# A change to a kernel

A Trainium2 kernel in raw Bass. Each change is traced through the code before it is run; then its result is given, and at the end why.

## The inputs

From the reference program:

~~~python
kernel_name = 'mk_recurrent_d4_jaxref_r8_1a9fc9'
~~~

The reference program's inputs, by name, type and shape:

~~~text
L0_attn_x: float32 [8, 256, 128]
L0_attn_Wg: float32 [192, 128]
L0_attn_Wi: float32 [192, 128]
L0_attn_conv_w: float32 [192, 1, 4]
L0_attn_conv_b: float32 [192]
L0_attn_lru_Wi: float32 [192, 192]
L0_attn_lru_bi: float32 [192]
L0_attn_lru_Wg: float32 [192, 192]
L0_attn_lru_bg: float32 [192]
L0_attn_lam: float32 [192]
L0_attn_Wo: float32 [128, 192]
L0_ffn_weight_fp8: float32 [128, 128]
L0_ffn_bias: float32 [128]
L0_ffn_input_scale: float32 [1]
L0_ffn_weight_scale: float32 [1]
L1_attn_Wq: float32 [128, 128]
L1_attn_bq: float32 [128]
L1_attn_Wk: float32 [128, 128]
L1_attn_bk: float32 [128]
L1_attn_Wv: float32 [128, 128]
L1_attn_bv: float32 [128]
L1_attn_Wp: float32 [128, 128]
L1_attn_bp: float32 [128]
L1_ffn_gate_w: float32 [8, 128]
L1_ffn_w1: float32 [8, 256, 128]
L1_ffn_w2: float32 [8, 128, 256]
L1_ffn_w3: float32 [8, 256, 128]
L2_attn_Wq: float32 [128, 128]
L2_attn_bq: float32 [128]
L2_attn_Wk: float32 [128, 128]
L2_attn_bk: float32 [128]
L2_attn_Wv: float32 [128, 128]
L2_attn_bv: float32 [128]
L2_attn_Wo: float32 [128, 128]
L2_attn_bo: float32 [128]
L2_attn_rel_bias: float32 [32, 16]
L2_ffn_w_gate: int32 [384, 128]
L2_ffn_w_up: int32 [384, 128]
L2_ffn_w_down: int32 [128, 384]
L3_attn_W_in: float32 [128, 512]
L3_attn_conv_w: float32 [256, 4]
L3_attn_conv_b: float32 [256]
L3_attn_W_x: float32 [256, 48]
L3_attn_W_dt: float32 [16, 256]
L3_attn_b_dt: float32 [256]
L3_attn_A_log: float32 [256, 16]
L3_attn_D_param: float32 [256]
L3_attn_W_out: float32 [256, 128]
L3_ffn_hash_kernel: float32 [128, 8]
L3_ffn_expert_w1: float32 [8, 128, 512]
L3_ffn_expert_w2: float32 [8, 512, 128]
~~~

## The kernel

This version passes the check below. Parts that the changes do not touch are left out, as marked.

~~~python
from contextlib import ExitStack
import numpy as np
import concourse.bass as bass
from concourse import mybir
F32 = mybir.dt.float32
F16 = mybir.dt.float16
BF16 = mybir.dt.bfloat16
I32 = mybir.dt.int32
U32 = mybir.dt.uint32
ALU = mybir.AluOpType
ACT = mybir.ActivationFunctionType
AX_X = mybir.AxisListType.X
P = 128
BATCH, SEQ, DIM = 8, 256, 128
TOK = BATCH * SEQ
CH = 512
NCH = TOK // CH
NT = TOK // P
BPC = CH // SEQ
HB = 96
NHB = 2
TAPS = 4
# ... lines 23 to 26 left out
G4 = 4
HH = 4
DH = 8
STRIP = HH * DH
HEADS = G4 * HH
# ... lines 32 to 35 left out
WIN = SEQ + P
# ... lines 37 to 50 left out
EXPERTS = 8
# ... lines 52 to 55 left out
    at, out = 0, {}
# ... lines 57 to 65 left out
    def at(self, name, n):
        return self.sems[name], n + self.base.get(name, 0)
def build(nc, x_in, pack0, packc, pack1, pack1f, pack2, far_keys, spread, onehot, wint, pack3, ew1, ew2, out):
    C0, N0 = columns(PACK0)
    with ExitStack() as ctx:
        def sb(name, shape, dt=F32):
            return ctx.enter_context(nc.sbuf_tensor(name, shape, dt))
# ... lines 73 to 75 left out
        xn = sb("xn", [P, TOK])
# ... lines 77 to 88 left out
        arena = sb("arena", [P, 24576])
        def WC(name):
            a, n = CC[name]
            return wc[:, a:a + n]
        def WA(l, name):
            a, n = CA[name]
            return wa[:, a:a + n]
        def WF(name):
            a, n = C1F[name]
            return wf[:, a:a + n]
        ps = ctx.enter_context(nc.psum_tensor("ps", [P, 8, CH], F32))
# ... lines 100 to 102 left out
        ident, inv_dim, ones = W0("ident"), W0("inv_dim"), W0("ones")
# ... lines 104 to 132 left out
        ln_var = sem("ln_var")
        ln_log = sem("ln_log")
        centre_made = sem("centre_made")
        ln_rec = sem("ln_rec")
# ... lines 137 to 187 left out
        def norm_dve(dve, l, meanwhile=None):
# ... lines 189 to 193 left out
            for c in range(NCH):
                dve.wait_ge(ln_rec, NCH * l + c + 1)
                dve.tensor_tensor(chunk(xn, c), chunk(ln_rstd, c), ps[:, c, :], ALU.mult).then_inc(xn_ready, 1)
        def norm_act(act, l, meanwhile=None):
# ... lines 198 to 204 left out
            for c in range(NCH):
# ... lines 206 to 210 left out
                act.activation(chunk(ln_rstd, c), ps[:, VAR_BANK[c], :], ACT.Ln, bias=W0("eps5")).then_inc(ln_log, 1)
                act.wait_ge(ln_log, NCH * l + c + 1)
# ... lines 213 to 265 left out
        def l0_act(act):
            act.preload_act_table_set("gelu_and_others")
            for i, (c, k) in enumerate(UNITS0):
                act.wait_ge(u_ps, i + 1)
                act.activation(y0[:, k, c * CH:(c + 1) * CH], ps[0:HB, i % 4, :], ACT.Identity,
                               scale=W0("conv_w", HB)[:, (k + 1) * TAPS - 1:(k + 1) * TAPS], bias=W0("conv_b", HB)[:, k:k + 1]).then_inc(u_sb, 1)
                act.wait_ge(g_ps, i + 1)
                act.activation(geluT[:, k, c * CH:(c + 1) * CH], ps[0:HB, VAR_BANK[i % 4], :], ACT.Gelu).then_inc(gelu_done, 1)
            def sigmoids(i):
# ... lines 275 to 277 left out
                act.activation(ig[:, k, c * CH:(c + 1) * CH], ps[0:HB, b, :], ACT.Sigmoid,
                               bias=W0("lru_bi", HB)[:, k:k + 1]).then_inc(sig_done, 1)
                act.wait_ge(gates_ps, 2 * i + 2)
                act.activation(al[:, k, c * CH:(c + 1) * CH], ps[0:HB, b + 1, :], ACT.Sigmoid,
                               bias=W0("lru_bg", HB)[:, k:k + 1]).then_inc(sig_done, 1)
            for hf in range(2):
                for i in range(4 * hf, 4 * hf + 4):
                    sigmoids(i)
                    if hf == 0:
# ... lines 287 to 290 left out
                        if i == 3:
                            sel.then_inc(sel_done, 1)
# ... lines 293 to 297 left out
                for k in range(NHB):
                    act.wait_ge(alpha_sq, 2 * hf + k + 1)
                    act.activation(half0(beta, hf, k), half0(beta, hf, k), ACT.Sqrt, bias=W0("one_eps6", HB), scale=-1.0).then_inc(beta_done, 1)
            act.wait_ge(q8_consts, 3)
            for c in range(NCH):
                act.wait_ge(f_ps, c + 1)
                act.activation(chunk(gate, c), ps[:, c, :], ACT.Silu, bias=W0("w8_bias"), scale=sws[:, :]).then_inc(gate_done, 1)
            binarize_act(act, ASEMS[0])
        def constants_dve(dve):
            dve.wait_ge(rest_in, 64)
            dve.tensor_copy(ident16[:, :], ident).then_inc(sel_done, 1)
# ... lines 309 to 352 left out
        def l0_dve(dve):
            step = lambda ins: dve_step(dve, ins)
            for i, (c, k) in enumerate(UNITS0):
# ... lines 356 to 358 left out
                for j in (2, 1, 0):
                    d = TAPS - 1 - j
                    ins = dve.scalar_tensor_tensor(yv[:, :, d:], uv[:, :, 0:SEQ - d], W0("conv_w", HB)[:, k * TAPS + j:k * TAPS + j + 1],
                                                   yv[:, :, d:], ALU.mult, ALU.add)
                    step(ins) if j else ins.then_inc(conv, 1)
# ... lines 364 to 400 left out
        sel_done = sem("sel_done")
        o = 0
        v_sb = take(TOK).rearrange("p (t c) -> p t c", c=P)
        q_st = take(G4 * TOK // 2).bitcast(F16).rearrange("p (g n) -> p g n", g=G4)
        k_st = take(G4 * TOK // 2).bitcast(F16).rearrange("p (g n) -> p g n", g=G4)
        k_pat = take(CH // 2).bitcast(F16)
        rep_sel = take(4 * CH // 2).bitcast(F16).rearrange("p (x n) -> p x n", x=4)
        halves = [take(CH // 2).bitcast(F16) for _ in range(8)]
        hi_f, lo_f = halves[0:4], halves[4:8]
        wo2 = take(2 * P).rearrange("p (j n) -> p j n", j=2)
        sel_den = take(STRIP)
        shift16 = take(P)
        row_max = [take(STRIP).rearrange("p (b g h) -> p b g h", b=2, g=G4) for _ in range(2)]
        neg_max = take(2 * G4 * P // 2).bitcast(F16).rearrange("p (b g c) -> p b g c", b=2, g=G4)
        q_b = [take(G4 * SEQ // 2).bitcast(F16).rearrange("p (g n) -> p g n", g=G4) for _ in range(2)]
        v_b = [take(2 * HEADS * 32).rearrange("p (k h c) -> p k h c", k=2, h=HEADS) for _ in range(2)]
        probs = [take(HH * 2 * SEQ).rearrange("p (h k n) -> p h k n", h=HH, k=2) for _ in range(2)]
        o_sb = take(2 * SEQ).rearrange("p (j n) -> p j n", j=2)
# ... lines 419 to 424 stand in the diff
        band16 = sb("band16", [P, 2, HEADS, BAND], F16)
        wint_sb = sb("wint", [P, 3 * HID2 * P], I32)
        w2f = wint_sb[:, :].bitcast(F32)
        ident16 = sb("ident16", [P, P], F16)
        spread16 = sb("spread16", [P, G4 * P], F16)
        bias_q = wf[:, 0:HEADS * WIN].rearrange("p (h n) -> p h n", h=HEADS)
        near32 = x_rows.rearrange("p t d -> p (t d)")[:, 0:HEADS * P].rearrange("p (h n) -> p h n", n=P)
        near16 = band16[:, :, :, :].rearrange("p j h n -> p (j h n)")[:, 0:HEADS * P].rearrange("p (h n) -> p h n", n=P)
        twice = x_rows.rearrange("p t d -> p (t d)")[:, HEADS * P:HEADS * P + P // 4].bitcast(F16)
        onehot_sb = probs[0].rearrange("p h k n -> p (h k n)")[0:BUCKETS, 0:2 * DIST]
        rows_sb = probs[1].rearrange("p h k n -> p (h k n)")[0:HEADS, 0:2 * DIST]
        b_far = sb("b_far", [P, 2, HEADS])
        base_row = sb("base_row", [P, 1])
# ... lines 438 to 441 left out
        neg_maxes = [neg_max, xq[:, 0:2 * G4 * P].bitcast(F16).rearrange("p (b g c) -> p b g c", b=2, g=G4)]
        wait_here = sb("wait_here", [1, 3])
        def pair(n):
            return ps[:, 2 * n:2 * n + 2, :].rearrange("p b n -> p (b n)")
# ... lines 446 to 449 left out
        UNITS = 8
# ... lines 451 to 456 left out
        def steps_of(l):
# ... lines 458 to 462 left out
                    if l == 1:
                        steps += [u + (b,) for u in EXTRA.get((b, kind, i), [])]
                        if (kind, i) == ("S2", 4) and 0 <= b < BATCH:
                            steps.append(("WB", b, b))
                        if (kind, i) == ("S2", 6) and 0 <= b < BATCH - 1:
                            steps.append(("WH", b + 1, b))
# ... lines 469 to 476 stand in the diff
                return MOE.at("ct_sb", 1)
            if kind == "XT":
                return MOE.at("xt_sb", i + 1)
            name, n = {"S1": ("ttr" if per > 1 else "s1_done", (b + 1) * (UNITS * per) + (i + 1) * per),
                       "S2": ("s2_done", b * UNITS + (i + 1)), "MT": ("mt_done", b + 1)}[kind]
            return A.at(name, n)
        def wait_pair(pe, A, l, use):
            n = RINGS[l].index(use) - 3
            if n >= 0:
# ... lines 486 to 494 stand in the diff
                       "s2_ps": UNITS * BATCH, "s2_done": UNITS * BATCH, "pv_done": G4 * BATCH, "o_done": BATCH,
                       "d_ps": BATCH, "d_done": BATCH, "r_ps": BATCH, "r_done": BATCH, "y_ps": BATCH, "y_done": BATCH}
        KPAT_ZEROED, SEL_MADE, ALL_ZEROED = 1, 10, 16
        attn_sems = {n: sem("attn_" + n) for n in ATTN_COUNTS}
        ASEMS = [Counted(attn_sems, {}), Counted(attn_sems, ATTN_COUNTS)]
        k_rows = sem("k_rows")
        oh_in, rows_ps, rows_ready, rows_out, tabs_in = (sem(n) for n in ("oh_in", "rows_ps", "rows_ready", "rows_out", "tabs_in"))
        band_ready = sem("band_ready")
        w2_in, w2_ready, wa2_in = sem("w2_in"), sem("w2_ready"), sem("wa2_in")
        def xn_wait(eng, l, c=NCH - 1):
            eng.wait_ge(xn_ready, NCH * l + c + 1)
        def attn_pe(pe, l, A):
            w = l - 1
            if l == 1:
# ... lines 509 to 566 stand in the diff
                        pe.wait_ge(*A.at("v_zeroed", ALL_ZEROED + 4))
                    if kind in IN_PAIR:
                        wait_pair(pe, A, l, (kind, i, b))
                        out_ = PAIRS[l][(kind, i, b)]
                    if kind == "CT":
                        pe.wait_ge(*MOE.at("tri_in", 16))
                        pe.wait_ge(*MOE.at("comb", 2))
                        for j, w_ in enumerate((tri1, ones)):
                            mm = pe.matmul(out_[:, j * CH:j * CH + NT * EXPERTS + 1], w_, both, start=True, stop=True)
                        mm.then_inc(MOE["ct_ps"], 1)
                    elif kind == "XT":
# ... lines 578 to 581 left out
                    elif kind == "MT":
# ... lines 583 to 585 left out
                        if l == 1:
                            pe.wait_ge(*A.at("s1_done", (b + 1) * UNITS))
# ... lines 588 to 602 left out
                    elif kind == "R":
                        pe.wait_ge(*A.at("d_done", b))
                        for n in range(4):
                            if l == 1:
                                mm = pe.matmul(ONE[:, n * P:(n + 1) * P], spread32[:, n * P:(n + 1) * P], rec_t, start=True, stop=True)
                                continue
                            pe.matmul(ONE[:, n * P:(n + 1) * P], spread16[:, n * P:(n + 1) * P], rec_hi, start=True, stop=False)
                            mm = pe.matmul(ONE[:, n * P:(n + 1) * P], spread16[:, n * P:(n + 1) * P], rec_lo, start=False, stop=True)
                        mm.then_inc(A["r_ps"], 1)
                    elif kind == "Y":
                        pe.wait_ge(*A.at("r_done", b))
                        for j in range(2):
# ... lines 615 to 628 stand in the diff
                        g, pr = i // 2, i % 2
                        for kb in range(2):
                            for j in range(2):
                                h = slice((2 * pr + j) * STRIP, (2 * pr + j + 1) * STRIP)
                                a = (2 * j + kb) * SEQ
                                mm = pe.matmul(out_[:, a:a + SEQ], k_st[h, g, b * SEQ + kb * P:b * SEQ + (kb + 1) * P], q_b[par][h, g, :],
                                               start=(l == 1 or kb == 0), stop=True, skip_group_check=(l == 2 and kb == 1))
                        if l == 2:
                            blocks = [out_[:, j * CH:(j + 1) * CH].rearrange("p (x n) -> p x n", n=P // 2) for j in range(2)]
                            tables = [near16[:, g * HH + 2 * pr + j, :] for j in range(2)]
                            twofold = lambda t: t.unsqueeze(1).broadcast_to([P, 2, t.shape[-1]])
                            for j in range(2):
                                full = out_[0:P // 2, j * CH:(j + 1) * CH].rearrange("p (x n) -> p x n", n=P)
# ... lines 642 to 645 left out
                    elif kind in ("PV", "PVL"):
                        bp, pp = (b, par) if kind == "PV" else (b - 1, 1 - par)
                        pe.wait_ge(*A.at("s2_done", bp * UNITS + (2 * i + 2)))
# ... lines 649 to 652 left out
                        for kb in range(2):
                            for h in range(HH):
                                mm = pe.matmul(ps[32 * h:32 * h + 32, 6, (i // 2) * SEQ:(i // 2 + 1) * SEQ],
                                               v_b[pp][:, kb, i * HH + h, :], probs[i % 2][:, h, kb, :],
                                               start=(i % 2 == 0 and kb == 0), stop=(i % 2 == 1 and kb == 1))
                        mm.then_inc(A["pv_done"], 1)
        def attn_act(act, l, A):
            w = l - 1
            if l == 2:
                xn_wait(act, 2)
                act.activation(x16[:, :, 0, :], xn[:, :].rearrange("p (c n) -> p c n", c=NCH), ACT.Copy).then_inc(rows_ready, 1)
            act.wait_ge(*A.at("bq_done", 1))
            def high(n):
                c, kind = PROJ[n]
                act.wait_ge(*A.at("proj_ps", n + 1))
                if n >= 4:
# ... lines 669 to 697 stand in the diff
                act.activation(w_hi, w_part(0), ACT.Copy, scale=W_UP).then_inc(MOE["w_hi"], 1)
            for kind, i, b in STEPS[l]:
                    par = b % 2
                    if kind == "MT":
                        act.wait_ge(*A.at("mt_ps", b + 1))
                        act.activation(q_b[par][:, :, :].rearrange("p g n -> p (g n)"), PAIRS[l][("MT", 0, b)], ACT.Copy).then_inc(A["mt_done"], 1)
                    elif kind == "O":
                        act.wait_ge(*A.at("pv_done", b * 4))
                        act.activation(o_sb[:, :, :].rearrange("p j n -> p (j n)"), ps[:, 6, :], ACT.Copy).then_inc(A["o_done"], 1)
                    elif kind == "Y":
                        act.wait_ge(*A.at("y_ps", b))
                        act.activation(s_sb[:, (b - 1) * SEQ:b * SEQ], ONE[:, 0:SEQ], ACT.Identity,
                                       bias=WA(w, "bo")).then_inc(A["y_done"], 1)
                    elif kind == "S2":
                        g, pr = i // 2, i % 2
                        act.wait_ge(*A.at("s2_ps", b * UNITS + (i + 1)))
                        if 4 * b + g >= 2:
                            act.wait_ge(*A.at("pv_done", b * 4 + (g - 1)))
                        act.activation(probs[g % 2][:, 2 * pr:2 * pr + 2, :, :].rearrange("p h k n -> p (h k n)"),
                                       PAIRS[l][("S2", i, b)], ACT.Exp).then_inc(A["s2_done"], 1)
                    elif kind == "CT":
                        act.wait_ge(*MOE.at("ct_ps", 1))
                        act.activation(counts1, PAIRS[l][(kind, i, b)].rearrange("p (j n) -> p j n", j=2)[:, :, 0:NT * EXPERTS + 1],
                                       ACT.Copy).then_inc(MOE["ct_sb"], 1)
                    elif kind == "XT":
                        act.wait_ge(*MOE.at("xt_ps", i + 1))
                        act.activation(x_rows[:, i * NT // 2:(i + 1) * NT // 2, 0:P], PAIRS[l][(kind, i, b)].rearrange("p (t d) -> p t d", d=P),
                                       ACT.Copy).then_inc(MOE["xt_sb"], 1)
                    elif kind == "WH":
                        act.wait_ge(*MOE.at("w_back", i))
                        act.activation(w_hi, w_part(i), ACT.Copy, scale=W_UP).then_inc(MOE["w_hi"], 1)
                    elif kind == "WB":
                        act.wait_ge(*MOE.at("w_lo", 2 * i + 1))
                        act.activation(w_home(i, 0), w_hi.rearrange("p (e n) -> p e n", e=2), ACT.Copy).then_inc(MOE["w_back"], 1)
        ttr_outs = [ttr_out, xq[:, 0:HH * SEQ].rearrange("p (h n) -> p h n", h=HH)]
        def attn_dve(dve, l, A):
# ... lines 734 to 738 left out
            dve.tensor_scalar(bq_s, WA(w, "bq"), QK_SCALE, None, ALU.mult).then_inc(A["bq_done"], 1)
            dve.tensor_scalar(WA(w, "Wq"), WA(w, "Wq"), QK_SCALE, None, ALU.mult).then_inc(A["bq_done"], 1)
# ... lines 741 to 745 left out
            if l == 2:
                dve.wait_ge(rows_out, 32)
                step(dve.tensor_copy(b_far[:, 0, :], bias_q[:, :, WIN - 1]))
                step(dve.tensor_scalar(b_far[:, 1, :], bias_q[:, :, WIN - 1], WC("far_rows"), None, ALU.mult))
                step(dve.tensor_copy(b_hi16[:, :, :], b_far[:, :, :]))
                step(dve.tensor_tensor(b_far[:, :, :], b_far[:, :, :], b_hi16[:, :, :], ALU.subtract))
                rows = neg_max[:, 1, :, :].rearrange("p g (h r) -> p g h r", r=STRIP)
                for k in range(2):
                    step(dve.tensor_copy(rows[:, :, :, 1 + 2 * k], b_hi16[:, k, :].rearrange("p (g h) -> p g h", g=G4)))
                    ins = dve.tensor_copy(rows[:, :, :, 2 + 2 * k], b_far[:, k, :].rearrange("p (g h) -> p g h", g=G4))
                    step(ins) if k == 0 else ins.then_inc(band_ready, 1)
            def low(n):
                c, kind = PROJ[n]
# ... lines 759 to 795 stand in the diff
                    par = b % 2
                    if kind == "RC":
                        dve.wait_ge(*MOE.at("m_in", 1))
                        dve.reciprocal(sums1, sums1).then_inc(MOE["rc"], 1)
                    elif kind == "TE":
                        route1_tiles(dve)
                    elif kind == "DD":
                        dve.wait_ge(*A.at("d_ps", b))
                        if l == 1:
                            dve.reciprocal(rec_t, ONE[:, 0:P]).then_inc(A["d_done"], 1)
                            continue
# ... lines 807 to 809 left out
                        dve.wait_ge(*A.at("rec_step", b * 2))
                        dve.tensor_tensor(rec_lo, rec_t, rec_hi, ALU.subtract).then_inc(A["d_done"], 1)
                    elif kind == "RR":
                        dve.wait_ge(*A.at("r_ps", b))
                        dve.tensor_tensor(o_sb.rearrange("p j n -> p (j n)"), o_sb.rearrange("p j n -> p (j n)"), ONE,
                                          ALU.mult).then_inc(A["r_done"], 1)
                    elif kind == "NM":
# ... lines 817 to 842 stand in the diff
            def step(ins):
                made[0] += 1
                ins.then_inc(A["v_zeroed"], 1)
            step(pool.memset(k_pat, 0.0))
            step(pool.memset(rep_sel, 0.0))
            step(pool.memset(shift16, 0.0))
            pool.wait_ge(sel_done, 1)
            pool.wait_ge(*A.at("v_zeroed", 3))
            step(pool.tensor_copy(shift16[:, 2 * DH:], ident[:, 0:P - 2 * DH]))
            channels = ident16[:, :].rearrange("p (h c) -> p h c", c=DH)
            for x, at in ((0, 1), (0, 3), (1, 2), (2, 1), (2, 2), (3, 3)):
                step(pool.tensor_copy(rep_sel[:, x, :].rearrange("p (h c) -> p h c", c=STRIP)[:, :, at * DH:(at + 1) * DH], channels))
# ... lines 855 to 857 left out
            pool.wait_ge(*A.at("v_zeroed", made[0]))
# ... lines 859 to 863 left out
            if l == 2:
                pool.wait_ge(rows_ready, 2)
                pool.tensor_tensor(x16[:, :, 1, :], xn[:, :].rearrange("p (c n) -> p c n", c=NCH), x16[:, :, 0, :],
                                   ALU.subtract).then_inc(A["v_zeroed"], 1)
                pool.tensor_tensor(twice, ident16[:, 0:P // 2], ident16[:, P // 2:], ALU.add).then_inc(A["v_zeroed"], 1)
                pool.wait_ge(*A.at("v_zeroed", ALL_ZEROED + 2))
                for i in range(2):
                    heads = slice(i * HEADS // 2, (i + 1) * HEADS // 2)
                    low = near16[P // 2:, heads, :]
                    pool.wait_ge(rows_ready, 3 + i)
                    pool.tensor_tensor(low, near32[P // 2:, heads, ::-1], low, ALU.subtract).then_inc(A["v_zeroed"], 1)
                pool.wait_ge(*A.at("v_zeroed", ALL_ZEROED + 4))
            pool.wait_ge(*A.at("v_done", 4))
            for b in range(-1, BATCH + 1):
                par = b % 2
                if exists("S1", b):
# ... lines 880 to 883 left out
                    for o2 in range(2):
                        ins = pool.tensor_copy(dst[:, :, o2, :, 2 * DH * o2:2 * DH * o2 + DH],
                                               src[:, :, o2, :].rearrange("p j (h c) -> p j h c", c=DH))
                    ins.then_inc(A["vb_done"], 1)
                if l == 2 and b == 1:
                    pool.wait_ge(w2_ready, 1)
                    pool.tensor_copy(w16_2[:, 0, :], w2f[:, 0:2 * HID2 * P]).then_inc(A["v_zeroed"], 1)
                    pool.wait_ge(*A.at("v_zeroed", ALL_ZEROED + 5))
                    pool.tensor_tensor(w16_2[:, 1, :], w2f[:, 0:2 * HID2 * P], w16_2[:, 0, :], ALU.subtract).then_inc(A["v_zeroed"], 1)
# ... lines 893 to 931 left out
        rt, rt1 = route_tables(take_band)
# ... lines 933 to 952 left out
        def top1(dve, step, n, rt, rt1):
            lg, code, s2 = rt["lg"], rt["code"], rt["s2"]
# ... lines 955 to 970 left out
        R1 = {n: sem("route1_" + n) for n in ("lg_ps", "lg_sb", "exp_in", "exp_done", "comb", "ct_sb", "m_in", "placed", "scat",
# ... lines 972 to 974 left out
        MOE = Counted(dict(R1, w_hi=conv, w_lo=gates_ps, w_back=sig_done, chain=h_step, ct_ps=rest_in, tri_in=w0_in,
# ... lines 976 to 978 left out
                           acc=ffn_sems["acc_done"], u=R1["lg_ps"], ut_ps=R1["lg_sb"], ut=R1["exp_in"], d=R1["exp_done"], eo=R1["comb"],
# ... lines 980 to 982 left out
        F2 = Counted(ffn_sems, {"h1_ps": N1, "h1_done": N1, "h3_ps": N1, "u_done": N1, "down": N1, "acc_done": NCH})
# ... lines 984 to 994 left out
        def ffn_pe(pe, F, U, w2):
# ... lines 996 to 1000 left out
            pe.sem_inc(F["down"], 2)
            for c in range(NCH):
                def down(j):
                    pe.wait_ge(*F.at("u_done", c * U + (j + 3)))
                    if j == 0:
                        pe.wait_ge(*F.at("acc_done", c + 1))
                    pe.matmul(ps[:, 6, :], w2(j), f_u[(j + c) % 2], start=(j == 0), stop=(j == U - 1)).then_inc(F["down"], 1)
                for j in range(U):
                    b = (j + c) % 2
                    pe.wait_ge(*F.at("h1_done", c * U + (j + 1)))
                    up(b, j, c).then_inc(F["h1_ps"], 1)
                    pe.wait_ge(*F.at("u_done", c * U + (j + 1)))
                    up(2 + b, U + j, c).then_inc(F["h3_ps"], 1)
# ... lines 1014 to 1017 left out
        def ffn_act(act, F, U):
            act.sem_inc(F["h1_done"], 2)
            act.sem_inc(F["acc_done"], 1)
            for c in range(NCH):
                for j in range(U):
                    b = (j + c) % 2
                    act.wait_ge(*F.at("h1_ps", c * U + (j + 1)))
                    act.wait_ge(*F.at("u_done", c * U + (j + 1)))
                    act.activation(f_act[b], ps[:, b, :], ACT.Silu, scale=1 / W_DQ).then_inc(F["h1_done"], 1)
                act.wait_ge(*F.at("down", c * U + (U + 2)))
                act.activation(chunk(gate, c), ps[:, 6, :], ACT.Silu).then_inc(F["acc_done"], 1)
        def ffn_dve(dve, F, U, chunk_done):
            dve.sem_inc(F["u_done"], 2)
            for c in range(NCH):
                for j in range(U):
                    b = (j + c) % 2
                    dve.wait_ge(*F.at("h1_done", c * U + (j + 3)))
                    dve.wait_ge(*F.at("h3_ps", c * U + (j + 1)))
                    dve.wait_ge(*F.at("down", c * U + (j + 1)))
                    dve.tensor_tensor(f_u[b], f_act[b], ps[:, 2 + b, :], ALU.mult).then_inc(F["u_done"], 1)
# ... lines 1038 to 1043 left out
        def route1_choose(dve, n):
            step = lambda ins: dve_step(dve, ins)
            if n == 1:
                dve.wait_ge(*MOE.at("lg_sb", 1))
            top1(dve, step, n, rt, rt1)
            if n == 2:
                dve.tensor_tensor(rt["e1"], over_e(rt1["t1"]), rt["lg"], ALU.subtract).then_inc(MOE["exp_in"], 1)
                dve.tensor_tensor(rt["e2"], over_e(rt1["t2"]), rt["s2"], ALU.subtract).then_inc(MOE["exp_in"], 1)
# ... lines 1052 to 1056 left out
        def route1_near(dve):
            step = lambda ins: dve_step(dve, ins)
            lg, s2 = rt["lg"], rt["s2"]
# ... lines 1060 to 1083 left out
        def route1_sums(pool):
            step = route1_step(pool)
            for k, near in enumerate((rt["diff"], rt["code"])):
# ... lines 1087 to 1091 left out
                ins = fold(step, pool, sums1[:, k, :], rt["s2"])
# ... lines 1093 to 1095 left out
        def route1_totals(pool):
# ... lines 1097 to 1099 left out
            for n, d in enumerate((1, 2, 4, 8)):
                to = runs1[n % 2]
# ... lines 1102 to 1108 left out
            for n, d in enumerate((1, 2, 4)):
                end, to = ends_of(n), ends_of(n + 1)
# ... lines 1111 to 1113 left out
            for d in (1, 2, 4, 8, 16, 32):
                n = min(d, N1P - d)
                ins = pool.tensor_scalar(number1[:, d:d + n], number1[:, 0:n], float(d), None, ALU.add)
# ... lines 1117 to 1161 left out
        def moe_pe(pe):
# ... lines 1163 to 1177 left out
            def up(j):
# ... lines 1179 to 1187 left out
                to = ps[:, j % 3, :]
# ... lines 1189 to 1231 left out
        def moe_act(act):
            def high(j):
                if j < N1:
                    act.wait_ge(*MOE.at("xp", j + 1))
                    if j >= 2:
                        act.wait_ge(*MOE.at("h", j - 1))
                    act.activation(x16h[j % 2], ps[:, 3 + j % 2, 0:P], ACT.Copy).then_inc(MOE["xhi"], 1)
# ... lines 1239 to 1260 left out
        def moe_dve(dve):
# ... lines 1262 to 1266 left out
            def low(j):
                if j < N1:
                    dve.wait_ge(*MOE.at("xhi", j + 1))
                    dve.tensor_tensor(x16l[j % 2], ps[:, 3 + j % 2, 0:P], x16h[j % 2], ALU.subtract).then_inc(MOE["xlo"], 1)
# ... lines 1271 to 1366 left out
        exp_in = [nc.dram_tensor(f"exp_in{k}", (SLOTS, ROW), F32, kind="Internal").ap() for k in range(2)]
# ... lines 1368 to 1380 left out
        S3 = {n: sem("m_" + n) for n in (
# ... lines 1382 to 1586 left out
        def l3_act(act):
# ... lines 1588 to 1590 left out
            def unshifted_tap(bank, n, c, k):
                act.wait_ge(M["in_ps"], n)
                act.activation(dt3[:, k, c * CH:(c + 1) * CH], ps[:, bank, :], ACT.Identity,
                               scale=W3("conv_w3")[:, (k + 1) * TAPS - 1:(k + 1) * TAPS],
                               bias=W3("conv_b3")[:, k:k + 1]).then_inc(M["tap3"], 1)
# ... lines 1596 to 1610 left out
            def size_dt(bank, n, c, k):
                act.wait_ge(M["dt_ps"], n)
                act.activation(sp3[:, k, c * CH:(c + 1) * CH], ps[:, bank, :], ACT.Abs,
                               bias=W3("b_dt")[:, k:k + 1]).then_inc(M["abs"], 1)
                act.activation(dt3[:, k, c * CH:(c + 1) * CH], ps[:, bank, :], ACT.Relu,
                               bias=W3("b_dt")[:, k:k + 1]).then_inc(M["plus"], 1)
# ... lines 1617 to 1739 left out
        def l3_dve(dve):
# ... lines 1741 to 1746 left out
            for k in range(NB):
                ins = dve.tensor_scalar(dD[:, k, :], ident, W3("D3")[:, k:k + 1], None, ALU.mult)
# ... lines 1749 to 1759 left out
            step(dve.tensor_copy(r3["lg"], ps[:, 4, 0:NT * E3].rearrange("p (t e) -> p t e", t=NT)))
# ... lines 1761 to 1766 left out
            def taps(bank, c, k):
# ... lines 1768 to 1770 left out
                for j in (2, 1, 0):
                    d = TAPS - 1 - j
                    ins = dve.scalar_tensor_tensor(yv[:, :, d:], uv[:, :, 0:SEQ - d], W3("conv_w3")[:, k * TAPS + j:k * TAPS + j + 1],
# ... lines 1774 to 1837 left out
            for i in range(NTL):
# ... lines 1839 to 1843 left out
                if i == UP_SLOT:
                    for h in range(2):
                        dve.wait_ge(*ROWS3.at("xe_in%d" % h, 32))
                    for k in range(2):
                        ids = xe[k][:, :, P]
                        step(dve.tensor_scalar(slot[:, k, :], ids, 0.0, 2.0 * TOK, ALU.is_equal, ALU.mult))
                        ins = dve.scalar_tensor_tensor(idx_g[:, k, :], ids, -1.0, slot[:, k, :], ALU.add, ALU.add)
# ... lines 1851 to 2116 left out
def _attention_parts(d, prefix, weights, biases, out_major):
    wq, wk, wv, wo = (d[prefix + n].T if out_major else d[prefix + n] for n in weights)
    bq, bk, bv, bo = (d[prefix + n] for n in biases)
    ob = np.zeros((HH, 32, G4, P), np.float32)
    ob[:, 0:DH] = wo.reshape(G4, HH, DH, P).transpose(1, 2, 0, 3)
    return {"Wq": wq, "Wk": wk, "Wv": wv, "Wo": ob.reshape(P, G4, P), "bq": bq[:, None], "bk": bk[:, None],
            "bv": np.broadcast_to(np.tile(bv, G4), (P, G4 * P)), "bo": bo[:, None]}
# ... lines 2124 to 2201 left out
~~~

## The check

Each version is built for the chip and then run in the instruction-level simulator with its race detector on. The run must end, and the outputs must be finite and agree with the reference within bounds. A version can fail by a data race, a semaphore race, a deadlock, NaN or inf, wrong values, a read of memory that it has not written, or a refusal by the build. The simulator fills memory that was never written with NaN and refuses most reads of bytes that still belong to an earlier tile.

## Change 1, to the kernel above

~~~diff
--- before.py
+++ after.py
@@ -419,6 +419,7 @@
         rec_t = take(P)
         rec_hi, rec_lo = (take(P // 2).bitcast(F16) for _ in range(2))
         bq_s = sb("bq_s", [P, 1])[:, :]
+        k_ones = sb("k_ones", [P, 1])[:, :]
         XROW = P + 2
         x_rows = take(NT * XROW).rearrange("p (t d) -> p t d", d=XROW)
         assert o <= 24576
@@ -469,8 +470,11 @@
             return steps
         STEPS = {l: steps_of(l) for l in (1, 2)}
         IN_PAIR = ("S1", "S2", "MT", "CT", "XT")
-        RINGS = {l: [u for u in STEPS[l] if u[0] in IN_PAIR] for l in (1, 2)}
+        FIRST = pair(1)
+        RINGS = {l: [u for u in STEPS[l] if u[0] in IN_PAIR and not (u[0] == "S1" and u[2] < 0)] for l in (1, 2)}
         PAIRS = {l: {u: pair(n % 3) for n, u in enumerate(RINGS[l])} for l in (1, 2)}
+        for l in (1, 2):
+            PAIRS[l].update({("S1", i, -1): FIRST for i in range(UNITS)})
         def released(A, kind, i, b):
             per = HH if A is ASEMS[1] else 1
             if kind == "CT":
@@ -486,9 +490,22 @@
                 pe.wait_ge(*released(A, *RINGS[l][n]))
         PROJ = [(c, kind) for c in range(NCH) for kind in "qk"]
         NREP = len(PROJ) * G4
+        PREPARE = '''D0 D1 LG R0 R1 R2 R3 R4 R5 R6 R7 D2 D3 WO V0 T1 R8 R9 F0 R10 R11 R12 F1 R13 R14 R15 F2 D4 D5 V1 T2 R16 R17 F3 R18 R19 R20 F4
+                     R21 R22 R23 F5 D6 D7 V2 V3 T3 R24 R25 F6 R26 R27 R28 F7 R29 R30 R31'''
+        PREPARE = [(u.rstrip("0123456789"), int("0" + u.lstrip("DLGRWOVFT"))) for u in PREPARE.split()]
+        PREPARE = {l: [u for u in PREPARE if l == 1 or u[0] not in ("LG", "T")] for l in (1, 2)}
+        IN_BANK = {l: [u for u in PREPARE[l] if u[0] in ("LG", "R", "WO", "V")] for l in (1, 2)}
+        BANKS = {l: {u: 4 + r % 4 for r, u in enumerate(IN_BANK[l])} for l in (1, 2)}
+        def by_act(l, m):
+            return m % 2 == 0 or (l == 1 and m // 2 % 2 == 1)
+        def evicted(A, m):
+            l = 1 if A is ASEMS[0] else 2
+            same = [n for n in range(m + 1) if by_act(l, n) == by_act(l, m)]
+            return A.at("rep_act" if by_act(l, m) else "rep_dve", len(same) + (1 if l == 1 and by_act(l, m) else 0))
+        N_ACT = len([m for m in range(NREP) if by_act(1, m)])
         ATTN_COUNTS = {"w_abs": 2, "w_mean": 1, "w_bin": 1 + G4, "bq_done": 2,
                        "proj_ps": len(PROJ), "proj_hi": len(PROJ), "proj_lo": len(PROJ),
-                       "rep_ps": NREP, "rep_act": NREP // 2, "rep_dve": NREP // 2,
+                       "rep_ps": NREP, "rep_act": N_ACT + 1, "rep_dve": NREP - N_ACT,
                        "v_ps": 4, "v_done": 4, "v_zeroed": 16, "zeroed": 1, "rec_step": 0, "wo_ps": 1, "wo_done": 3,
                        "nm_done": 0, "vb_done": BATCH, "mt_ps": BATCH, "mt_done": BATCH,
                        "s1_ps": UNITS * BATCH, "s1_done": UNITS * BATCH, "ttr": 0,
@@ -509,58 +526,84 @@
                 pe.wait_ge(A["w_bin"], 1 + G4)
             xn_wait(pe, l)
             pe.wait_ge(*A.at("bq_done", 2))
+            def scores(to, i, b):
+                g, pr = i // 2, i % 2
+                for qb in range(2):
+                    for j in range(2):
+                        h = slice((2 * pr + j) * STRIP, (2 * pr + j + 1) * STRIP)
+                        a = (2 * j + qb) * SEQ
+                        mm = pe.matmul(to[:, a:a + SEQ], q_st[h, g, (b + 1) * SEQ + qb * P:(b + 1) * SEQ + (qb + 1) * P],
+                                       k_st[h, g, (b + 1) * SEQ:(b + 2) * SEQ], start=True, stop=True)
+                mm.then_inc(A["s1_ps"], 1)
             def dense(n):
                 c, kind = PROJ[n]
                 xn_wait(pe, l, c if l == 1 else NCH - 1)
                 if n >= 2:
                     pe.wait_ge(*A.at("proj_lo", n - 1))
                 pe.matmul(ps[:, n % 2, :], WA(w, "W" + kind), chunk(xn, c), start=True, stop=True).then_inc(A["proj_ps"], 1)
-            dense(0)
-            dense(1)
-            if l == 2:
-                pe.wait_ge(rows_ready, 1)
-            if l == 1:
-                for t in range(NT):
-                    mm = pe.matmul(ps[:, 2, t * EXPERTS:(t + 1) * EXPERTS], xn[:, t * P:(t + 1) * P], WF("gate_w"),
-                                   start=True, stop=True)
-                mm.then_inc(MOE["lg_ps"], 1)
-            for t in range(NT):
-                mm = pe.matmul(ps[:, 4 + t // 4, (t % 4) * P:(t % 4 + 1) * P], xn[:, t * P:(t + 1) * P], WA(w, "Wv"),
-                               start=True, stop=True)
-                if t % 4 == 3:
+            def wait_bank(r):
+                kind, n = IN_BANK[l][r]
+                if kind == "LG":
+                    pe.wait_ge(*MOE.at("lg_sb", 1))
+                elif kind == "WO":
+                    pe.wait_ge(*A.at("wo_done", 3))
+                elif kind == "V":
+                    pe.wait_ge(*A.at("v_done", n + 1))
+                else:
+                    pe.wait_ge(*evicted(A, n))
+            for kind, n in PREPARE[l]:
+                if kind in ("LG", "R", "WO", "V"):
+                    bank = BANKS[l][(kind, n)]
+                    r = IN_BANK[l].index((kind, n))
+                    if r >= 4:
+                        wait_bank(r - 4)
+                if kind == "D":
+                    dense(n)
+                    if l == 2 and n == 1:
+                        pe.wait_ge(rows_ready, 1)
+                elif kind == "LG":
+                    for t in range(NT):
+                        mm = pe.matmul(ps[:, bank, t * EXPERTS:(t + 1) * EXPERTS], xn[:, t * P:(t + 1) * P], WF("gate_w"),
+                                       start=True, stop=True)
+                    mm.then_inc(MOE["lg_ps"], 1)
+                elif kind == "V":
+                    for t in range(4 * n, 4 * n + 4):
+                        mm = pe.matmul(ps[:, bank, (t % 4) * P:(t % 4 + 1) * P], xn[:, t * P:(t + 1) * P], WA(w, "Wv"),
+                                       start=True, stop=True)
                     mm.then_inc(A["v_ps"], 1)
-            pe.wait_ge(sel_done, 2)
-            pe.wait_ge(*A.at("v_zeroed", SEL_MADE))
-            for j in range(2):
-                pe.matmul(ps[:, 3, j * P:(j + 1) * P], ident, WA(w, "Wo")[:, 2 * j * P:(2 * j + 1) * P], start=True, stop=False)
-                pe.matmul(ps[:, 3, j * P:(j + 1) * P], shift16, WA(w, "Wo")[:, (2 * j + 1) * P:(2 * j + 2) * P], start=False, stop=True)
-            pe.matmul(ps[:, 3, 2 * P:2 * P + STRIP], shift16, WC("sel_sum"), start=True, stop=True).then_inc(A["wo_ps"], 1)
-            dense(2)
-            dense(3)
-            if l == 1:
-                pe.wait_ge(*MOE.at("lg_sb", 1))
-            for m in range(NREP):
-                c, g, k = m // (2 * G4), m % (2 * G4) // 2, m % 2
-                n = 2 * c + k
-                if g == 0:
-                    pe.wait_ge(*A.at("proj_lo", n + 1))
-                if m == 1:
-                    pe.wait_ge(*A.at("wo_done", 3))
-                if m == 2:
-                    pe.wait_ge(*A.at("v_done", 4))
-                if m >= 6:
-                    pe.wait_ge(*A.at("rep_dve" if k else "rep_act", (m - 6) // 2 + 1))
-                pe.matmul(ps[:, 2 + m % 6, :], rep_sel[:, 2 * k, g * P:(g + 1) * P], hi_f[n % 4], start=True, stop=False)
-                pe.matmul(ps[:, 2 + m % 6, :], rep_sel[:, 2 * k + 1, g * P:(g + 1) * P], lo_f[n % 4], start=False, stop=True)\
-                    .then_inc(A["rep_ps"], 1)
-                if g == G4 - 1 and k and 2 * c + 5 < len(PROJ):
-                    dense(2 * c + 4)
-                    dense(2 * c + 5)
-            pe.wait_ge(*A.at("rep_act", NREP // 2))
-            pe.wait_ge(*A.at("rep_dve", NREP // 2))
+                elif kind == "WO":
+                    pe.wait_ge(sel_done, 2)
+                    pe.wait_ge(*A.at("v_zeroed", SEL_MADE))
+                    for j in range(2):
+                        pe.matmul(ps[:, bank, j * P:(j + 1) * P], ident, WA(w, "Wo")[:, 2 * j * P:(2 * j + 1) * P], start=True, stop=False)
+                        pe.matmul(ps[:, bank, j * P:(j + 1) * P], shift16, WA(w, "Wo")[:, (2 * j + 1) * P:(2 * j + 2) * P], start=False, stop=True)
+                    pe.matmul(ps[:, bank, 2 * P:2 * P + STRIP], shift16, WC("sel_sum"), start=True, stop=True).then_inc(A["wo_ps"], 1)
+                elif kind == "R":
+                    c, g, k = n // (2 * G4), n % (2 * G4) // 2, n % 2
+                    d = 2 * c + k
+                    if g == 0:
+                        pe.wait_ge(*A.at("proj_lo", d + 1))
+                    if n == 0:
+                        pe.wait_ge(sel_done, 2)
+                        pe.wait_ge(*A.at("v_zeroed", SEL_MADE))
+                    pe.matmul(ps[:, bank, :], rep_sel[:, 2 * k, g * P:(g + 1) * P], hi_f[d % 4], start=True, stop=False)
+                    pe.matmul(ps[:, bank, :], rep_sel[:, 2 * k + 1, g * P:(g + 1) * P], lo_f[d % 4], start=False, stop=True)\
+                        .then_inc(A["rep_ps"], 1)
+                elif kind == "F":
+                    if n == 0:
+                        for m in (2 * G4 - 3, 2 * G4 - 2, 2 * G4 - 1):
+                            pe.wait_ge(*evicted(A, m))
+                    else:
+                        pe.wait_ge(*released(A, "S1", n - 1, -1))
+                    scores(FIRST, n, -1)
+            for m in (NREP - 3, NREP - 2, NREP - 1):
+                pe.wait_ge(*evicted(A, m))
+            pe.wait_ge(*released(A, "S1", UNITS - 1, -1))
             pe.wait_ge(*A.at("zeroed", 1))
             pe.wait_ge(*A.at("v_zeroed", ALL_ZEROED))
             for kind, i, b in STEPS[l]:
+                    if kind == "S1" and b < 0:
+                        continue
                     par = b % 2
                     if kind == "S2" and (i, b) == (0, 0) and l == 2:
                         pe.wait_ge(band_ready, 1)
@@ -615,14 +658,7 @@
                             mm = pe.matmul(ONE[:, 0:SEQ], wo2[:, j, :], o_sb[:, j, :], start=(j == 0), stop=(j == 1))
                         mm.then_inc(A["y_ps"], 1)
                     elif kind == "S1":
-                        g, pr = i // 2, i % 2
-                        for qb in range(2):
-                            for j in range(2):
-                                h = slice((2 * pr + j) * STRIP, (2 * pr + j + 1) * STRIP)
-                                a = (2 * j + qb) * SEQ
-                                mm = pe.matmul(out_[:, a:a + SEQ], q_st[h, g, (b + 1) * SEQ + qb * P:(b + 1) * SEQ + (qb + 1) * P],
-                                               k_st[h, g, (b + 1) * SEQ:(b + 2) * SEQ], start=True, stop=True)
-                        mm.then_inc(A["s1_ps"], 1)
+                        scores(out_, i, b)
                     elif kind == "S2":
                         if i == 0:
                             pe.wait_ge(*A.at("mt_done", b + 1))
@@ -669,29 +705,34 @@
                     act.wait_ge(*A.at("rep_ps", 2 * G4 * (n // 2 - 1)))
                 act.activation(hi_f[n % 4], ps[:, n % 2, :], ACT.Identity, bias=bq_s if kind == "q" else WA(w, "bk"))\
                     .then_inc(A["proj_hi"], 1)
-            high(0)
-            high(1)
-            act.wait_ge(*A.at("wo_ps", 1))
-            act.activation(wo2.rearrange("p j n -> p (j n)"), ps[:, 3, 0:2 * P], ACT.Copy).then_inc(A["wo_done"], 1)
             by_group = lambda t: t.rearrange("p (m o h) -> p m o h", o=2, h=HH)
-            act.activation(by_group(sel_den)[:, :, 1, :], by_group(ps[:, 3, 2 * P:2 * P + STRIP])[:, :, 1, :], ACT.Copy).then_inc(A["wo_done"], 1)
-            act.activation(by_group(sel_den)[:, :, 0, :], by_group(WC("sel_sum"))[:, :, 0, :], ACT.Copy).then_inc(A["wo_done"], 1)
-            if l == 2:
-                act.wait_ge(tabs_in, 32)
-                act.wait_ge(S3["zeroed"], 16 * 7)
-                for i in range(2):
-                    heads = slice(i * HEADS // 2, (i + 1) * HEADS // 2)
-                    act.activation(near16[:, heads, :], near32[:, heads, ::-1], ACT.Copy).then_inc(rows_ready, 1)
-            high(2)
-            high(3)
-            for c in range(NCH):
-                for g in range(G4):
-                    m = 2 * (G4 * c + g)
-                    act.wait_ge(*A.at("rep_ps", m + 1))
-                    act.activation(q_st[:, g, c * CH:(c + 1) * CH], ps[:, 2 + m % 6, :], ACT.Copy).then_inc(A["rep_act"], 1)
-                if 2 * c + 5 < len(PROJ):
-                    high(2 * c + 4)
-                    high(2 * c + 5)
+            if l == 1:
+                act.wait_ge(k_rows, 16 * HH)
+                act.activation(k_ones, k_pat[:, 0:1], ACT.Copy).then_inc(A["rep_act"], 1)
+            for kind, n in PREPARE[l]:
+                if kind == "D":
+                    high(n)
+                    if l == 2 and n == 3:
+                        act.wait_ge(tabs_in, 32)
+                        act.wait_ge(S3["zeroed"], 16 * 7)
+                        for i in range(2):
+                            heads = slice(i * HEADS // 2, (i + 1) * HEADS // 2)
+                            act.activation(near16[:, heads, :], near32[:, heads, ::-1], ACT.Copy).then_inc(rows_ready, 1)
+                elif kind == "WO":
+                    bank = BANKS[l][(kind, n)]
+                    act.wait_ge(*A.at("wo_ps", 1))
+                    act.activation(wo2.rearrange("p j n -> p (j n)"), ps[:, bank, 0:2 * P], ACT.Copy).then_inc(A["wo_done"], 1)
+                    act.activation(by_group(sel_den)[:, :, 1, :], by_group(ps[:, bank, 2 * P:2 * P + STRIP])[:, :, 1, :], ACT.Copy).then_inc(A["wo_done"], 1)
+                    act.activation(by_group(sel_den)[:, :, 0, :], by_group(WC("sel_sum"))[:, :, 0, :], ACT.Copy).then_inc(A["wo_done"], 1)
+                elif kind == "R" and by_act(l, n):
+                    c, g, k = n // (2 * G4), n % (2 * G4) // 2, n % 2
+                    act.wait_ge(*A.at("rep_ps", n + 1))
+                    to = (k_st if k else q_st)[:, g, c * CH:(c + 1) * CH]
+                    if k:
+                        act.wait_ge(*A.at("rep_act", 1))
+                        act.activation(to, ps[:, BANKS[l][("R", n)], :], ACT.Identity, bias=k_ones).then_inc(A["rep_act"], 1)
+                    else:
+                        act.activation(to, ps[:, BANKS[l][("R", n)], :], ACT.Copy).then_inc(A["rep_act"], 1)
             if l == 1:
                 route1_exps(act)
                 act.wait_ge(rest_in, 64)
@@ -759,37 +800,56 @@
                 dve.wait_ge(*A.at("proj_hi", n + 1))
                 dve.scalar_tensor_tensor(lo_f[n % 4], ps[:, n % 2, :], bq_s if kind == "q" else WA(w, "bk"), hi_f[n % 4],
                                          ALU.add, ALU.subtract).then_inc(A["proj_lo"], 1)
-            low(0)
-            low(1)
-            if l == 1:
-                dve.wait_ge(*MOE.at("lg_ps", 1))
-                dve.wait_ge(S3["zeroed"], 16 * 7)
-                dve.tensor_copy(rt["lg"], ps[:, 2, 0:NT * EXPERTS].rearrange("p (t e) -> p t e", t=NT)).then_inc(MOE["lg_sb"], 1)
-            for t in range(4):
-                dve.wait_ge(*A.at("v_ps", t + 1))
-                dve.tensor_tensor(v_sb[:, 4 * t:4 * t + 4, :].rearrange("p t c -> p (t c)"), ps[:, 4 + t, :], WA(w, "bv"),
-                                  ALU.add).then_inc(A["v_done"], 1)
             if l == 1:
                 table = spread16[:, :].rearrange("p (s h c) -> p s h c", s=G4, h=HH)
                 step(dve.tensor_scalar(table[:, :, :, 2 * DH:3 * DH], table[:, :, :, 0:DH], WC("neg_lo_rec"), -1.0, ALU.mult, ALU.mult))
                 step(dve.scalar_tensor_tensor(table[:, :, :, 0:DH], table[:, :, :, 0:DH], WC("neg_lo_rec"), table[:, :, :, 0:DH],
                                               ALU.mult, ALU.add))
                 step(dve.tensor_copy(spread32, spread16[:, :]))
-            low(2)
-            low(3)
+            def row_maxima(i, b):
+                par = b % 2
+                g, pr = i // 2, i % 2
+                dve.wait_ge(*A.at("s1_ps", b * UNITS + (UNITS + i + 1)))
+                scores = PAIRS[l][("S1", i, b)]
+                if l == 1:
+                    firsts = neg_maxes[1 - par].rearrange("p b g (h r) -> p b g h r", r=STRIP)[:, :, g, 2 * pr:2 * pr + 2, 0]
+                    dve.tensor_reduce(firsts.rearrange("p b h -> p h b"), scores.rearrange("p (h b n) -> p h b n", h=2, b=2), AX_X, ALU.max,
+                                      negate=True).then_inc(A["s1_done"], 1)
+                    return
+                unit = (b + 1) * UNITS + i
+                if unit >= 2:
+                    dve.wait_ge(*A.at("ttr", (unit - 1) * HH))
+                dve.memset(wait_here[:, unit % 2:unit % 2 + 1], 0.0)
+                for j in range(2):
+                    for qb in range(2):
+                        a, n, h = P - qb * P, 2 * j + qb, 2 * pr + j
+                        ins = dve.tensor_tensor_reduce(ttr_outs[unit % 2][:, n, :], scores[:, n * SEQ:(n + 1) * SEQ],
+                                                       bias_q[:, g * HH + h, WIN - a - SEQ:WIN - a][:, ::-1], 1.0, -3e38, ALU.add, ALU.max,
+                                                       row_max[1 - par][:, qb, g, h:h + 1])
+                        ins.then_inc(A["ttr"], 1)
             dve.wait_ge(k_rows, 16 * HH * (1 if l == 1 else 4))
-            for c in range(NCH):
-                for g in range(G4):
-                    m = 2 * (G4 * c + g) + 1
-                    dve.wait_ge(*A.at("rep_ps", m + 1))
-                    dve.tensor_tensor(k_st[:, g, c * CH:(c + 1) * CH], ps[:, 2 + m % 6, :], k_pat, ALU.add).then_inc(A["rep_dve"], 1)
-                if 2 * c + 5 < len(PROJ):
-                    low(2 * c + 4)
-                    low(2 * c + 5)
-                if l == 1:
-                    if c < 2:
-                        route1_choose(dve, c + 1)
-                    elif c == 2:
+            for kind, n in PREPARE[l]:
+                if kind == "D":
+                    low(n)
+                elif kind == "LG":
+                    dve.wait_ge(*MOE.at("lg_ps", 1))
+                    dve.wait_ge(S3["zeroed"], 16 * 7)
+                    dve.tensor_copy(rt["lg"], ps[:, BANKS[l][(kind, n)], 0:NT * EXPERTS].rearrange("p (t e) -> p t e", t=NT))\
+                        .then_inc(MOE["lg_sb"], 1)
+                elif kind == "V":
+                    dve.wait_ge(*A.at("v_ps", n + 1))
+                    dve.tensor_tensor(v_sb[:, 4 * n:4 * n + 4, :].rearrange("p t c -> p (t c)"), ps[:, BANKS[l][(kind, n)], :], WA(w, "bv"),
+                                      ALU.add).then_inc(A["v_done"], 1)
+                elif kind == "R" and not by_act(l, n):
+                    c, g = n // (2 * G4), n % (2 * G4) // 2
+                    dve.wait_ge(*A.at("rep_ps", n + 1))
+                    dve.tensor_tensor(k_st[:, g, c * CH:(c + 1) * CH], ps[:, BANKS[l][(kind, n)], :], k_pat, ALU.add).then_inc(A["rep_dve"], 1)
+                elif kind == "F":
+                    row_maxima(n, -1)
+                elif kind == "T":
+                    if n < 3:
+                        route1_choose(dve, n)
+                    else:
                         route1_near(dve)
             dve.memset(wait_here[:, 2:3], 0.0).then_inc(A["zeroed"], 1)
             for kind, i, b in STEPS[l]:
@@ -817,26 +877,8 @@
                         dve.wait_ge(*released(A, "S1", UNITS - 1, b))
                         dve.tensor_scalar(neg_max.rearrange("p b g (h r) -> p b g h r", r=STRIP)[:, :, :, :, 0], row_max[1 - par], -1.0, None,
                                           ALU.mult).then_inc(A["nm_done"], 1)
-                    elif kind == "S1":
-                        g, pr = i // 2, i % 2
-                        dve.wait_ge(*A.at("s1_ps", b * UNITS + (UNITS + i + 1)))
-                        if l == 1:
-                            firsts = neg_maxes[1 - par].rearrange("p b g (h r) -> p b g h r", r=STRIP)[:, :, g, 2 * pr:2 * pr + 2, 0]
-                            dve.tensor_reduce(firsts.rearrange("p b h -> p h b"),
-                                              PAIRS[l][("S1", i, b)].rearrange("p (h b n) -> p h b n", h=2, b=2), AX_X, ALU.max, negate=True)\
-                                .then_inc(A["s1_done"], 1)
-                            continue
-                        unit = (b + 1) * UNITS + i
-                        if unit >= 2:
-                            dve.wait_ge(*A.at("ttr", (unit - 1) * HH))
-                        dve.memset(wait_here[:, unit % 2:unit % 2 + 1], 0.0)
-                        for j in range(2):
-                            for qb in range(2):
-                                a, n, h = P - qb * P, 2 * j + qb, 2 * pr + j
-                                ins = dve.tensor_tensor_reduce(ttr_outs[unit % 2][:, n, :], PAIRS[l][("S1", i, b)][:, n * SEQ:(n + 1) * SEQ],
-                                                               bias_q[:, g * HH + h, WIN - a - SEQ:WIN - a][:, ::-1], 1.0, -3e38, ALU.add, ALU.max,
-                                                               row_max[1 - par][:, qb, g, h:h + 1])
-                                ins.then_inc(A["ttr"], 1)
+                    elif kind == "S1" and b >= 0:
+                        row_maxima(i, b)
         def attn_pool(pool, l, A):
             pool.wait_ge(x_ready, NCH * l)
             made = [0]
~~~

### Trace

1. The hunks in order.
 - `k_ones`, a [P,1] F32 tensor, is added.
 - The ring drops `S1` at b=-1, and those eight units get `FIRST = pair(1)`, banks 2 and 3.
 - `PREPARE`, `IN_BANK`, `BANKS` (4 to 7), `by_act` and `evicted` are added, and the `rep_act`/`rep_dve` totals change.
 - PE preparation follows `PREPARE`, with `scores` used for the F units.
 - ACT gains a `k_pat` copy and half of the layer-1 K evictions.
 - DVE moves the `spread16`/`spread32` work and the `k_rows` wait earlier, and runs `row_maxima` inside preparation.
 - The main loops skip or shorten `S1` accordingly.

2. Does the string parse? `"R10".rstrip(digits)` is `R` and its number is 10. `LG` and `WO` strip to an empty string, so `int("0")` gives 0. The list holds D0..D7, R0..R31, V0..V3, F0..F7, WO, LG and T1..T3. Layer 2 drops LG and T. Every unit is present.

3. Bank rotation, layer 1. LG takes bank 4, R0 5, R1 6, R2 7, R3 4, R4 5, R5 6, R6 7, R7 4, WO 5, V0 6, R8 7.
 - R3 waits `lg_sb` and R4 waits evicted(0).
 - WO (index 9) waits R4 (index 5), and V0 waits R5.
 - R10 (index 13) waits `wo_done` 3, and R11 waits `v_done` 1.
 - There are 38 bank units. The last four, R28..R31, hold indices 34..37.
 Each reuse waits for its previous reader, so no PE write meets an ACT or DVE read in banks 4 to 7.

4. Counts. In layer 1 `by_act` gives 0,2,3,4,6,7 of each eight to ACT and 1,5 to DVE, so N_ACT=24. `rep_act` totals 25 with the `k_ones` copy, and `rep_dve` totals 8. evicted(0) is 2, evicted(7) is 7, and evicted(5) on DVE is 2. Layer 2 has no copy and splits even/odd, with bases 25 and 8 added by `A.at`. evicted(31) in layer 2 is `rep_dve` 8+16. Each semaphore is incremented by one engine in its own order, so no foreign increment can satisfy a wait.

5. Could the three streams deadlock? PE, ACT and DVE all walk `PREPARE` in one order.
 - D2 waits `proj_lo` 1 and D4 waits `proj_lo` 3, both produced by earlier entries.
 - R8 waits `proj_lo` 3, after D2. R24 waits `proj_lo` 7, after D6.
 - `high(4)` waits `rep_ps` 8, met by R7. `high(6)` waits 16, met by R15, which precedes F2 and D6.
 - ACT reaches `route1_exps` after preparation. The old DVE ran `route1_near` before its last K evictions; T3 likely adds no wait on the exponentials.
 No cycle appears in the printed waits.

6. Do F units read finished Q and K? For b=-1 `scores` reads columns 0..255, inside chunk 0. F0 waits evicted(5), (6) and (7). In layer 1 that covers ACT units 0,2,3,4,6,7 and DVE units 1,5. In layer 2 evicted(7) covers K units 1,3,5,7 on DVE, and evicted(6) covers Q. ACT and DVE are strict FIFO, and the last completion count covers earlier ones.

7. Bank pair 2,3 between F units: F1 waits released(`S1`,0,-1), which is `s1_done` 1 in layer 1 and `ttr` 4 in layer 2. F7 waits 7 or 28. The loop is entered after 8 or 32. The DVE side waits `s1_ps` (-1)*8+8+i+1 = i+1, matching one increment per `scores`.

8. Entering the ring: its first three uses take banks 0 to 5 with no `wait_pair`. Before them PE waits evicted(29), (30), (31) and FIRST's release. R28 is an ACT unit covered by evicted(30). Banks 0 and 1 were drained by `proj_lo` 7 and 8, awaited before R24 and R25. That handover is closed.

9. `k_ones`. ACT waits `k_rows` 64, copies `k_pat[:, 0:1]`, and K evictions wait `rep_act` 1 before using it as bias. The bias is F32, per partition, in SBUF, legal by the Trainium skill's page "ScalarE: Activation LUTs". This needs `k_pat` constant along columns in layer 1. Only the first HH DMAs have landed there, while layer 2 waits four times as many (far keys) and stays on DVE. The name and split suggest plain ones rows; the DMAs themselves are left out. Layer 2's Pool memset of `k_pat` follows `x_ready` NCH*2, after all layer-1 work.

10. Does `row_maxima` now write `neg_max` before something clears it? PE formerly waited `v_zeroed` 16 before b=-1 scores; now F0 has seen only 10. Pool steps 1..10 are the three memsets, the shift copy and six selector copies; 11..16 are partly left out. In layer 2 DVE writes `neg_max[:, 1, ...]` before `band_ready`, ahead of any printed wait on those Pool steps. A Pool clear of `neg_max` would already clash there, which points to DVE clearing it. The six remaining steps fit `v_b`, whose reader still follows the full wait. The unseen lines leave a residue of doubt, not a finding.

11. The moved `spread32` write. Formerly `lg_ps`, `v_ps` and `S3["zeroed"]` waits preceded it. The steps chain through `dve_step`. Where `spread32` lives is left out; a clash with the zeroing DMA's source cannot be shown. `rt["lg"]` keeps its own `S3["zeroed"]` wait.

12. Layer 2 extras. `rows_ready` 1 is still awaited after D1 and before R0 touches bank 4. `near16` keeps `tabs_in` and the zeroed wait. Early `ttr_outs` writes use `ttr_out` and `xq`; the aliases of `ttr_out` are left out. Consecutive units reuse a buffer only after `ttr` (unit-1)*4. `bias_q` was read after `rows_out` 32, before preparation. The early `k_rows` wait depends on a Pool memset that waits only `x_ready`; the other DMA conditions are not printed.

13. Weighing: bank rotation, counts, ordering and readiness all close. The riskiest new access is F0's early read of `q_st`/`k_st` with its `neg_max` write. The read is closed by `for m in (2 * G4 - 3, 2 * G4 - 2, 2 * G4 - 1)`. What remains is hidden placement of `spread32`, `ttr_out` and the clears, where a data race would be the likely failure. The forecast is a pass.

Verdict before the run: it passes the check (chance of passing: 73 in 100).

### Result

The version passed the check. It also gave the right result on a Trainium2 chip.

## Why change 1 passed

A near version failed with a data race:

~~~text
RaceCondition: Single-core race (core 0)
READ(arena) without proper synchronization with prior op WRITE(arena) which is Activation instruction #362, but this READ is only synchronized with Activation instructions through #360.
Prior Instruction I-8054 : ACT Activation wait:S[ln_var]>=9 out=[dt.float32@arena_set:[[24576, 128], [1, 512]]] in=[dt.float32@ps_set+2048:[[4096, 128], [1, 512]], dt.float32@w0_set+384:[[1941, 128], [1, 1]], 1, 0] func=ActivationFunctionType.Ln  update:S[ln_log]++1
[cut]
~~~

From that version to this one:

~~~diff
--- before.py
+++ after.py
@@ -502,9 +502,9 @@
             l = 1 if A is ASEMS[0] else 2
             same = [n for n in range(m + 1) if by_act(l, n) == by_act(l, m)]
-            return A.at("rep_act" if by_act(l, m) else "rep_dve", len(same))
+            return A.at("rep_act" if by_act(l, m) else "rep_dve", len(same) + (1 if l == 1 and by_act(l, m) else 0))
         N_ACT = len([m for m in range(NREP) if by_act(1, m)])
         ATTN_COUNTS = {"w_abs": 2, "w_mean": 1, "w_bin": 1 + G4, "bq_done": 2,
                        "proj_ps": len(PROJ), "proj_hi": len(PROJ), "proj_lo": len(PROJ),
-                       "rep_ps": NREP, "rep_act": N_ACT, "rep_dve": NREP - N_ACT,
+                       "rep_ps": NREP, "rep_act": N_ACT + 1, "rep_dve": NREP - N_ACT,
                        "v_ps": 4, "v_done": 4, "v_zeroed": 16, "zeroed": 1, "rec_step": 0, "wo_ps": 1, "wo_done": 3,
                        "nm_done": 0, "vb_done": BATCH, "mt_ps": BATCH, "mt_done": BATCH,
@@ -516,5 +516,4 @@
         ASEMS = [Counted(attn_sems, {}), Counted(attn_sems, ATTN_COUNTS)]
         k_rows = sem("k_rows")
-        k_ones_made = ln_log
         oh_in, rows_ps, rows_ready, rows_out, tabs_in = (sem(n) for n in ("oh_in", "rows_ps", "rows_ready", "rows_out", "tabs_in"))
         band_ready = sem("band_ready")
@@ -708,4 +707,7 @@
                     .then_inc(A["proj_hi"], 1)
             by_group = lambda t: t.rearrange("p (m o h) -> p m o h", o=2, h=HH)
+            if l == 1:
+                act.wait_ge(k_rows, 16 * HH)
+                act.activation(k_ones, k_pat[:, 0:1], ACT.Copy).then_inc(A["rep_act"], 1)
             for kind, n in PREPARE[l]:
                 if kind == "D":
@@ -728,5 +730,5 @@
                     to = (k_st if k else q_st)[:, g, c * CH:(c + 1) * CH]
                     if k:
-                        act.wait_ge(k_ones_made, 1)
+                        act.wait_ge(*A.at("rep_act", 1))
                         act.activation(to, ps[:, BANKS[l][("R", n)], :], ACT.Identity, bias=k_ones).then_inc(A["rep_act"], 1)
                     else:
@@ -827,6 +829,4 @@
                         ins.then_inc(A["ttr"], 1)
             dve.wait_ge(k_rows, 16 * HH * (1 if l == 1 else 4))
-            if l == 1:
-                dve.tensor_copy(k_ones, k_pat[:, 0:1]).then_inc(k_ones_made, 1)
             for kind, n in PREPARE[l]:
                 if kind == "D":
~~~

The break was likeliest at the count that hands over `k_ones`. Here ACT makes it after `act.wait_ge(k_rows, 16 * HH)` and increments `rep_act`. Each layer-1 K eviction on ACT first meets `act.wait_ge(*A.at("rep_act", 1))`; those left on DVE add `k_pat` and do not read `k_ones`. The extra count is carried by `+ (1 if l == 1 and by_act(l, m) else 0)` in `evicted` and by `"rep_act": N_ACT + 1`, so layer 2's base is 25.

The near version used `k_ones_made = ln_log`, and DVE incremented it once. The norm in `norm_act` waits absolutely: `act.wait_ge(ln_log, NCH * l + c + 1)`. The message's Ln waits `ln_var` 9, so l=2 and c=0, and the following wait is for `ln_log` 9. Eight earlier Ln results plus the DVE copy already give 9. That wait passes before this Ln has landed, and a later read of the arena is ordered only through Activation #360, not #362. The reader is not named; it is likely the ACT instruction after that wait. `k_ones_made` 1 was likewise already met by layer 0's norm, so it did not guard `k_ones`.

The rule comes from the code: on a shared counter raised by 1 at a time, a target must count every increment that can land ahead of the one it is to prove.

The trace in hindsight. Step 4 with step 9 decides it: one `k_ones` increment, then evicted(0)=2, evicted(7)=7 and a layer-2 base of 25, with the K evictions behind `rep_act` 1. Step 13 named F0's early read as the riskiest access, while the near version shows the `k_ones` counter to be a riskier one. Steps 9, 10, 11 and 12 rested partly on left-out lines: the contents of `k_pat`, the clears of `neg_max`, the places of `spread32` and `ttr_out`, and the conditions on the `k_rows` DMAs. The simulator and chip results settle that these gave no failure in the runs made.

To carry over. When a change adds a producer's increment to a semaphore already used with absolute targets, recount every later wait and layer base on it, and check that the new wait cannot be met by older increments.
